# A change to a kernel

A Trainium2 kernel in raw Bass. Each change is traced through the code before it is run; then its result is given, and at the end why.

## The inputs

The reference program's inputs, by name, type and shape:

~~~text
x: float32 [8, 128, 256]
ctx_2048: float32 [8, 128, 256]
mask_BxSxS2_ff0: float32 [8, 128, 128]
mask_BxS2_bk0: bool [8, 128]
g_xattn: float32 [4]
g_ffn: float32 [4]
L0_xattn_ssm_kernel: float32 [16, 256]
L0_xattn_D: float32 [16]
L0_ffn_router_w: float32 [32, 256]
L0_ffn_e_bias: float32 [32]
L0_ffn_W_gate: float32 [32, 256, 128]
L0_ffn_W_up: float32 [32, 256, 128]
L0_ffn_W_down: float32 [32, 128, 256]
L0_ffn_shared_gate: float32 [256, 256]
L0_ffn_shared_up: float32 [256, 256]
L0_ffn_shared_down: float32 [256, 256]
L1_xattn_Wq: float32 [256, 256]
L1_xattn_bq: float32 [256]
L1_xattn_Wkv: float32 [256, 512]
L1_xattn_bkv: float32 [512]
L1_xattn_Wp: float32 [256, 256]
L1_xattn_bp: float32 [256]
L1_ffn_router_w: float32 [16, 256]
L1_ffn_router_bias: float32 [16]
L1_ffn_Wu: float32 [16, 256, 128]
L1_ffn_Wg: float32 [16, 256, 128]
L1_ffn_Wd: float32 [16, 128, 256]
L1_ffn_Su: float32 [1, 256, 256]
L1_ffn_Sg: float32 [1, 256, 256]
L1_ffn_Sd: float32 [1, 256, 256]
L2_xattn_Wq: float32 [256, 256]
L2_xattn_bq: float32 [256]
L2_xattn_Wk: float32 [256, 256]
L2_xattn_bk: float32 [256]
L2_xattn_Wv: float32 [256, 256]
L2_xattn_bv: float32 [256]
L2_ffn_gate_w: float32 [1024, 256]
L2_ffn_gate_b: float32 [1024]
L2_ffn_val_w: float32 [1024, 256]
L2_ffn_val_b: float32 [1024]
L2_ffn_out_w: float32 [256, 1024]
L2_ffn_out_b: float32 [256]
L3_ffn_Wg: float32 [256, 8]
L3_ffn_w1: float32 [8, 256, 1024]
L3_ffn_w2: float32 [8, 1024, 256]
~~~

## The kernel

This version passes the check below. Parts that the changes do not touch are left out, as marked.

~~~python
from contextlib import ExitStack
import concourse.bass as bass
from concourse import mybir
P = 128
NT = 8
T = P * NT
D = 256
DC = D // P
LN_EPS = 1e-5
MAGIC = 12582912.0
F32 = mybir.dt.float32
BF16 = mybir.dt.bfloat16
F16 = mybir.dt.float16
I32 = mybir.dt.int32
U8 = mybir.dt.uint8
ALU = mybir.AluOpType
# ... lines 17 to 22 stand in the diff
    def mark(self, ins):
        self.n += 1
        return ins.then_inc(self.sem, 1)
    def wait(self):
        self.eng.wait_ge(self.sem, self.n)
    def step(self, ins):
        self.mark(ins)
        self.wait()
def build(nc, A, out):
    ctx = ExitStack()
    sems = {}
    def sem(name):
        if name not in sems:
            sems[name] = ctx.enter_context(nc.semaphore(name))
        return sems[name]
    def sb(name, shape, dt=F32):
        return ctx.enter_context(nc.sbuf_tensor(name, shape, dt))
    with ctx:
        psum = ctx.enter_context(nc.psum_tensor("psum", [P, 8 * 512], F32))
        bank = [psum[:, i * 512:(i + 1) * 512] for i in range(8)]
        x = sb("x", [P, NT, D])
        xn = sb("xn", [P, NT, D])
# ... lines 45 to 47 left out
        ident = sb("ident", [P, P])
# ... lines 49 to 51 left out
        onesb = sb("onesb", [P, P], BF16)
        gates = sb("gates", [P, 8])
        tg = sb("tg", [P, 8])
        stats = sb("stats", [P, NT, 6])
        mv = sb("mv", [P, NT, 2])
        std = sb("std", [P, NT])
# ... lines 58 to 65 stand in the diff
            def f32(self, *shape):
                n = 1
                for s in shape:
                    n *= s
                v = self.buf[:, self.at:self.at + n]
                self.at += n
                assert self.at <= self.size, self.at
                return shaped(v, shape)
            def bf16(self, *shape):
                n = 1
                for s in shape:
                    n *= s
                words = (n + 1) // 2
                v = self.buf[:, self.at:self.at + words].bitcast(BF16)
                self.at += words
                assert self.at <= self.size, self.at
                return shaped(v, shape)
            def f16(self, *shape):
                v = self.bf16(*shape)
                return v.bitcast(F16)
# ... lines 86 to 91 left out
        def bcast(ap, axis, n):
            dims = [list(d) for d in ap.ap]
            dims.insert(axis, [0, n])
            return bass.AP(tensor=ap.tensor, offset=ap.offset, ap=dims)
# ... lines 96 to 102 left out
        def tile_stats(seq, tiles):
            merge_stats(seq)
            for t in tiles:
                seq.mark(nc.vector.bn_stats(stats[:, t, :], x[:, t, :]))
            unmerged.extend(tiles)
# ... lines 108 to 180 left out
        def l0x_gpsimd(pool):
# ... lines 182 to 198 left out
            for h in range(H0):
                if h >= KVS:
                    pool.wait_ge(sem("conv_done"), h - KVS + 1)
                for c in range(DC):
                    rows = cTr[:, c, :].rearrange("p (b s) -> p b s", b=NT)[:, :, h * HD0:(h + 1) * HD0]
# ... lines 204 to 234 left out
        def l0x_vector(dve, seq):
            ln_vector(dve, seq, 0)
            dve.wait_ge(sem("xnT_ready"), 4)
            for h in range(H0):
# ... lines 239 to 248 left out
                nc.vector.tensor_reduce(
                    z.rearrange("p c (b s) -> p (c b) s", b=NT)[:, :, h * HD0:(h + 1) * HD0],
                    prod[:, s].rearrange("p c (b j i) -> p (c b) j i", b=NT, j=HD0),
                    AX.X, ALU.add).then_inc(sem("z_ready"), 1)
            dve.wait_ge(sem("tg_ready"), 1)
            for t in range(0, NT, 2):
# ... lines 255 to 258 left out
                seq.mark(nc.vector.scalar_tensor_tensor(x[:, t:t + 2, :].rearrange("p a d -> p (a d)"),
                                                        bank[4 + t // 2][:], tg[:, 0:1],
                                                        x[:, t:t + 2, :].rearrange("p a d -> p (a d)"),
# ... lines 262 to 267 stand in the diff
                self.name, self.E, self.K, self.C, self.gate = name, E, K, C, gate
                self.slots = E * C
                self.y_done = 16 * stores
                self.before = earlier.totals() if earlier else {}
# ... lines 272 to 274 left out
                self.x_dram = nc.dram_tensor(f"{name}_x_dram", [self.slots + K * T, D], F32)
                self.y_dram = nc.dram_tensor(f"{name}_y_dram", [self.slots, D], F32)
# ... lines 277 to 295 left out
                self.idx_from = sb(f"{name}_idx_from", [P, NT, K], I32)
            def sem(self, what):
                return sem(f"moe_{what}")
            def wait(self, eng, what, n):
# ... lines 300 to 306 stand in the diff
                sp.wait_ge(sem("small_consts"), 1)
                sp.dma_start(self.x_dram[0:self.slots, :].rearrange("(g p) d -> p g d", p=P),
                             bcast(zeros[:], 1, self.blocks)).then_inc(self.sem("cleared"), 16)
            def constants(self, pool):
                nc.gpsimd.iota(self.code_base[:], pattern=[[-self.C, self.E]], base=int(self.BIG), channel_multiplier=0,
                               allow_small_or_imprecise_dtypes=True).then_inc(self.sem("consts"), 1)
                nc.gpsimd.iota(self.spare[:], pattern=[[P, NT], [T, self.K]], base=self.slots, channel_multiplier=1,
                               allow_small_or_imprecise_dtypes=True).then_inc(self.sem("consts"), 1)
            def positions_tensor(self, pe, ps):
                E = self.E
                self.wait(pe, "sel_ready", 1)
                pe.wait_ge(sem("small_consts"), 2)
# ... lines 319 to 323 left out
                last.then_inc(self.sem("pos_ready"), 1)
            def slots_vector(self, dve, seq, ps):
                E, K = self.E, self.K
                pos = ps[:, 0:NT * E].rearrange("p (t e) -> p t e", t=NT)
# ... lines 328 to 341 left out
                nc.vector.tensor_tensor(self.idx_to[:], self.idx_f, self.spare[:], ALU.add).then_inc(self.sem("idx_ready"), 1)
                nc.vector.tensor_tensor(self.idx_from[:], self.slot, self.kept, ALU.mult).then_inc(self.sem("idx_ready"), 1)
# ... lines 344 to 354 left out
                            in_=xn[:, t, :], in_offset=None).then_inc(self.sem("scattered"), 16)
            def load_rows_sync(self, sp):
                self.wait(sp, "scattered", 16 * NT * self.K)
                rows = self.x_dram[0:self.slots, :].rearrange("(g p) d -> p g d", p=P)
                for n in range(3):
                    some = slice(self.part * n, min(self.part * (n + 1), self.blocks))
# ... lines 361 to 371 left out
                        last.then_inc(self.sem("rowsT_blocks"), 1)
# ... lines 373 to 380 left out
                        nc.scalar.copy(self.rowsT[:, c, g0 * P:g0 * P + w], bank[2 + n % 2][:, 0:w]).then_inc(self.sem("rowsT_ready"), 1)
# ... lines 382 to 406 left out
                                                       x[:, t, :], ALU.mult, ALU.add).then_inc(self.sem("added"), 1)
# ... lines 408 to 412 left out
        class Dense:
            def __init__(self, name, n, gate, w, loaded, hid, scratch, scale=None, earlier=0, ends=False):
                self.name, self.n, self.gate, self.w, self.loaded = name, n, gate, w, loaded
                self.hid, self.scratch, self.scale, self.earlier = hid, scratch, scale, earlier
                self.ends = ends
            def sem(self, what):
                return sem(f"dense_{what}")
            def wait(self, eng, what, n):
                per_chunk = 4 if what in ("down_done", "x_added") else 2
                eng.wait_ge(self.sem(what), n + per_chunk * self.earlier)
            def up_tensor(self, pe, m):
                w = self.w(m)
                self.loaded(pe, m)
                for half in range(2):
                    u = 2 * m + half
                    if u >= 2:
                        self.wait(pe, "h_ready", u - 1)
                    for j in range(2):
                        for c in range(DC):
                            last = nc.tensor.matmul(bank[2 * half + j][:], w[:, (j * DC + c) * P:(j * DC + c + 1) * P],
                                                    xnT[:, c, half * 512:(half + 1) * 512], start=(c == 0), stop=(c == DC - 1))
                    last.then_inc(self.sem("up_done"), 1)
            def down_tensor(self, pe, m):
                w = self.w(m)
                for half in range(2):
                    self.wait(pe, "h_ready", 2 * m + half + 1)
                    for t2 in range(2):
                        v = 4 * m + 2 * half + t2
                        if v >= 4:
                            self.wait(pe, "x_added", v - 3)
                        for i in range(2):
                            t = half * 4 + t2 * 2 + i
                            last = nc.tensor.matmul(bank[4 + v % 4][:, i * D:(i + 1) * D], self.hid[:, m % 2, t * P:(t + 1) * P],
                                                    w[:, 2 * DC * P:2 * DC * P + D], start=True, stop=True)
                        last.then_inc(self.sem("down_done"), 1)
            def tensor(self, pe):
                for m in range(self.n + 1):
                    if m < self.n:
                        self.up_tensor(pe, m)
                    if m:
                        self.down_tensor(pe, m - 1)
            def scalar(self, act):
                for m in range(self.n):
                    for half in range(2):
                        u = 2 * m + half
                        self.wait(act, "up_done", u + 1)
                        if u >= 2:
                            self.wait(act, "h_ready", u - 1)
                        nc.scalar.activation(self.scratch[:, half, :], bank[2 * half][:], ACT.Silu).then_inc(self.sem("silu_done"), 1)
            def vector(self, dve, seq):
                def up(m):
                    for half in range(2):
                        u = 2 * m + half
                        self.wait(dve, "silu_done", u + 1)
                        if m >= 2:
                            self.wait(dve, "down_done", 4 * (m - 2) + 2 * half + 2)
                        nc.vector.tensor_tensor(self.hid[:, m % 2, half * 512:(half + 1) * 512], self.scratch[:, half, :],
                                                bank[2 * half + 1][:], ALU.mult).then_inc(self.sem("h_ready"), 1)
                def down(m):
                    for v in range(4 * m, 4 * m + 4):
# ... lines 473 to 483 left out
                                                           ALU.mult, ALU.add).then_inc(self.sem("x_added"), 1)
                        else:
                            for i in range(2):
                                ins = nc.vector.scalar_tensor_tensor(x[:, t + i, :], bank[4 + v % 4][:, i * D:(i + 1) * D],
# ... lines 488 to 491 left out
                            ins.then_inc(self.sem("x_added"), 1)
# ... lines 493 to 500 left out
        zeros = sb("zeros", [P, D])
# ... lines 502 to 505 left out
        before = sb("before", [P, P], BF16)
# ... lines 507 to 509 left out
        E0, K0, C0, NG0, TOPG = 32, 4, 40, 8, 3
        GE = E0 // NG0
        r = Region(arena, ARENA)
        moe0 = Moe("moe0", E0, K0, C0, 4, r.f32(E0 * C0 // P, D), r, 4)
# ... lines 514 to 528 left out
        exp_s = r.f32(2, P)
        exp_h = r.f32(2, P)
        exp_hT = r.f32(2, C0)
        y0 = r.f32(E0, D)
        RING0 = 8
# ... lines 534 to 537 left out
        def l0f_sync(sp):
            sp.dma_start(rw0[:], A["l0_router"].rearrange("(c p) e -> p c e", p=P)).then_inc(sem("small_loaded"), 16)
            sp.dma_start(ebias[:], A["l0_ebias"].rearrange("(o n) -> o n", o=1).to_broadcast([P, E0])).then_inc(sem("small_loaded"), 16)
            sp.dma_start(SH0[:], A["l0_shared"].rearrange("m p n -> p m n")).then_inc(sem("small_loaded"), 16)
            moe0.clear_rows(sp)
            for s in range(RING0):
                sp.dma_start(w0[:, s, :], A["l0_experts"][s]).then_inc(sem(f"ring_loaded{s}"), 16)
        def l0f_sync2(sp):
# ... lines 546 to 552 stand in the diff
            nc.gpsimd.memset(zeros[:], 0.0).then_inc(sem("small_consts"), 1)
            nc.gpsimd.affine_select(out=before[:], in_=onesb[:], compare_op=ALU.is_ge, fill=0.0, base=-1,
                                    pattern=[[1, P]], channel_multiplier=-1).then_inc(sem("small_consts"), 1)
            moe0.constants(pool)
            nc.gpsimd.memset(bp2[:], 0.0).then_inc(sem("small_consts"), 1)
            nc.gpsimd.memset(bv4[:], 0.0).then_inc(sem("small_consts"), 1)
            nc.gpsimd.memset(onesf[:], 1.0).then_inc(sem("small_consts"), 1)
            pool.wait_ge(sem("small_consts"), 5)
            nc.gpsimd.affine_select(out=first_row[:], in_=onesf[:], compare_op=ALU.is_ge, fill=0.0, base=0,
                                    pattern=[[0, P]], channel_multiplier=-1).then_inc(sem("small_consts"), 1)
# ... lines 563 to 565 left out
        def l0f_tensor(pe):
# ... lines 567 to 575 left out
            moe0.wait(pe, "idx_ready", 2)
            shared0.tensor(pe)
            l1x_values_tensor(pe)
            moe0.rows_tensor(pe)
            with pe.Fori(0, E0 // RING0) as it:
                def up(s):
                    e = it * RING0 + s
# ... lines 583 to 607 stand in the diff
                    if 1 <= s <= RING0:
# ... lines 609 to 615 stand in the diff
            nc.scalar.activation(scores0.rearrange("p t e -> p (t e)"), bank[4][:, 0:NT * E0], ACT.Sigmoid).then_inc(sem("scores0_ready"), 1)
            shared0.scalar(act)
            l1x_values_scalar(act)
            moe0.rows_scalar(act)
            with act.Fori(0, E0 // RING0) as it:
# ... lines 621 to 635 stand in the diff
            ln_vector(dve, seq, 1)
            dve.wait_ge(sem("scores0_ready"), 1)
            dve.wait_ge(sem("small_loaded"), 16 * 3)
            seq.mark(nc.vector.memset(gval[:, :, NG0:2 * NG0], NONE))
# ... lines 640 to 642 left out
            hi1, lo1, hi2, lo2, top, mid, low, second = gtmp
# ... lines 644 to 658 left out
            nc.vector.tensor_copy(moe0.selb, moe0.sel).then_inc(moe0.sem("sel_ready"), 1)
# ... lines 660 to 668 left out
            moe0.wait(dve, "rowsT_ready", (moe0.blocks + 3) // 4 * DC)
            with dve.Fori(0, E0 // RING0) as it:
                def slots(s):
                    nc.vector.tensor_copy(exp_x[:, s % 4], moe0.rowsT[:, :, bass.ds((it * RING0 + s) * C0, C0)]).then_inc(sem("exp_x_ready"), 1)
                slots(0)
                slots(1)
                for s in range(RING0 + 1):
                    e = it * RING0 + s
# ... lines 677 to 692 stand in the diff
                seq.mark(nc.vector.max(top8[:, t, :], val[:, t, 0:n]))
            seq.wait()
            seq.step(nc.vector.memset(top8[:, :, k:8], NONE))
            for t in range(NT):
# ... lines 697 to 702 stand in the diff
        wq2 = sb("wq2", [P, DC, D])
        wkv2 = sb("wkv2", [P, DC, 2 * D])
# ... lines 705 to 722 left out
        rv.at = RING0 * 768
# ... lines 724 to 735 left out
        r.at = overlay
        SRING2, ESLOTS2, RSLOTS2 = 3, 3, 5
        LAG2, TURN_LAG2, COPY_LAG2 = 6, 4, 3
        HALF_BASE = 1024.0
# ... lines 740 to 746 stand in the diff
        def turned_by_tensor(n):
# ... lines 748 to 754 left out
        def l1x_sync(sp):
            sp.wait_ge(sem("small_consts"), 4)
# ... lines 757 to 765 left out
        def l1x_gpsimd(pool):
            nc.gpsimd.memset(minus_base[:], -HALF_BASE).then_inc(sem("small_consts"), 1)
            nc.gpsimd.memset(identh[:], 0.0).then_inc(sem("small_consts"), 1)
# ... lines 769 to 774 stand in the diff
            nc.gpsimd.memset(qz2_words[ROWS:P, 0], 0.0).then_inc(sem("pads2_ready"), 1)
# ... lines 776 to 797 left out
                sp.wait_ge(sem("values2_done"), n - RSLOTS2 + 1)
# ... lines 799 to 875 left out
                last.then_inc(sem("values2_done"), 1)
            U = H2 * NT
            pe.wait_ge(sem("small_consts"), 9)
# ... lines 879 to 886 left out
            pe.wait_ge(sem("small_consts"), 6)
# ... lines 888 to 895 left out
                    last.then_inc(sem("proj2_done"), 1)
# ... lines 897 to 932 left out
                    act.wait_ge(sem("values2_done"), n - RSLOTS2 + 1)
# ... lines 934 to 954 left out
        def take2(dve, seq, j, dst, first, n, banks=4):
# ... lines 956 to 1020 left out
                dve.wait_ge(sem("values2_done"), GH2 * NT * (g + 1))
# ... lines 1022 to 1038 left out
                dve.wait_ge(sem("proj2_done"), b + 1)
# ... lines 1040 to 1044 left out
        def small_softmax_vector(dve, seq, n, E, ps, shifted, probs, mx, total):
# ... lines 1046 to 1048 left out
            nc.vector.tensor_tensor(shifted, lg, bcast(mx, 2, E), ALU.subtract).then_inc(sem("router_shifted"), 1)
# ... lines 1050 to 1056 left out
        def router_tensor(pe, E, w, ps):
            for t in range(NT):
                for c in range(DC):
# ... lines 1060 to 1069 stand in the diff
        total3 = r.f32(NT)
# ... lines 1071 to 1134 stand in the diff
        r = Region(arena, ARENA)
        r.at = 19 * 1024
# ... lines 1137 to 1159 left out
        class Attention:
            def __init__(self, name, gate, q, k, v, earlier):
                self.name, self.gate, self.q, self.k, self.v, self.earlier = name, gate, q, k, v, earlier
            def sem(self, what):
                return sem(f"attn_{what}")
            def wait(self, eng, what, n):
                per_run = NT if what in ("p_ready", "out_done") else 2
                eng.wait_ge(self.sem(what), n + per_run * self.earlier)
# ... lines 1168 to 1183 left out
            def scalar(self, act):
                for b in range(NT):
                    self.wait(act, "nmax_ready", b // 4 + 1)
                    nc.scalar.activation(p4[:, b, :], s4[:, b, :], ACT.Exp, bias=nmax4[:, b:b + 1],
                                         accum_out=sum4[:, b:b + 1]).then_inc(self.sem("p_ready"), 1)
                for i in range(2):
                    self.wait(act, "p_blocks", i + 1)
                    nc.scalar.copy(pT4[:, 4 * i:4 * i + 4, :].rearrange("p b q -> p (b q)"), bank[6 + i]).then_inc(self.sem("pT_ready"), 1)
            def vector(self, dve, seq, mask, offset=None, valid=None):
# ... lines 1193 to 1205 left out
                for b in range(NT):
# ... lines 1207 to 1210 left out
                    seq.mark(nc.vector.scalar_tensor_tensor(x[:, b, :], bank[b // 2][:, b % 2 * D:(b % 2 + 1) * D], coef4[:, b:b + 1],
                                                            x[:, b, :], ALU.mult, ALU.add))
                seq.wait()
                tile_stats(seq, (NT - 2, NT - 1))
# ... lines 1215 to 1221 stand in the diff
                             (bv4[0:1, :], A["l2_bv"].rearrange("(o n) -> o n", o=1))):
                sp.dma_start(dst, src).then_inc(sem("l2x_loaded"), 16)
        def l2x_sync2(sp):
            shared0.wait(sp, "down_done", 8)
            for j, name in enumerate(("l2_wq", "l2_wk", "l2_wv")):
                sp.dma_start(wx4[:, j], A[name].rearrange("(c p) n -> p c n", p=P)).then_inc(sem("l2x_loaded"), 16)
        L2X_LOADS = 16 * 8
        def l2x_tensor(pe):
# ... lines 1230 to 1239 left out
            for t in range(NT):
                if t % 2 == 0:
                    pe.wait_ge(sem("qk4_ready"), t // 2 + 1)
                ps = bank[t // 2][:, t % 2 * D:(t % 2 + 1) * D]
# ... lines 1244 to 1270 left out
        NW = DC * HID
# ... lines 1272 to 1276 left out
        r.at = 14 * 1024
# ... lines 1278 to 1289 left out
        r.at = 10 * 1024
# ... lines 1291 to 1314 left out
        def split3(seq, part, left, src):
# ... lines 1316 to 1319 left out
            return nc.vector.tensor_copy(part(2), left)
        def bias5_vector(dve, seq):
            dve.wait_ge(sem("l2f_bias_loaded"), 32)
            seq.mark(nc.vector.memset(invT5, 0.0))
# ... lines 1324 to 1331 stand in the diff
        def wabs_scalar(act):
# ... lines 1333 to 1336 left out
                nc.scalar.activation(wjunk5, w5[:, j, :], ACT.Abs, accum_out=wabs5[:, j:j + 1]).then_inc(sem("wabs_done"), 1)
# ... lines 1338 to 1344 stand in the diff
            for j in range(3):
                seq.mark(nc.vector.tensor_scalar(w5[:, j, :], w5[:, j, :], igam5[:, j:j + 1], 1.0, ALU.mult, ALU.min))
# ... lines 1347 to 1350 left out
            for j in range(3):
                nc.vector.tensor_scalar(w5q[:, j, :], w5[:, j, :], MAGIC, None, ALU.subtract).then_inc(sem("w5q_ready"), 1)
        def l2f_tensor(pe):
# ... lines 1354 to 1366 left out
            def up(t):
# ... lines 1368 to 1386 left out
            def down(t):
                pe.wait_ge(sem("hqT5_ready"), t + 1)
                if t == 0:
                    pe.wait_ge(sem("w5q_ready"), 3)
                if t >= 2:
                    pe.wait_ge(sem("y5_ready"), t - 1)
                for c in range(HC):
                    last = nc.tensor.matmul(bank[6 + t % 2][:, 0:D], hqT5[:, t % 2, c * P:(c + 1) * P],
                                            w5q[:, 2, c * D:(c + 1) * D], start=(c == 0), stop=(c == HC - 1))
                last.then_inc(sem("down5_done"), 1)
# ... lines 1397 to 1426 left out
        def gam_vector(dve, seq):
            dve.wait_ge(sem("wsum_done"), 1)
            seq.step(nc.vector.tensor_scalar(gam5[:], bank[0][:, 0:3], 1.0 / (D * HID), 1e-5, ALU.mult, ALU.max))
            nc.vector.reciprocal(igam5[:], gam5[:]).then_inc(sem("gam5_ready"), 1)
# ... lines 1431 to 1504 left out
        E7, K7, C7, FF7 = 8, 2, 320, 1024
        FC7 = FF7 // P
        JT7 = [(0, P), (P, P), (2 * P, C7 - 2 * P)]
        rw7 = sb("rw7", [P, DC, E7])
# ... lines 1509 to 1515 stand in the diff
        total7 = r.f32(NT)
        val7 = r.f32(NT, E7 + 8)
        top7 = r.f32(NT, 8)
        rep7 = r.f32(NT, E7 + 8)
        h7 = r.f32(2, FC7, C7)
        y7 = r.f32(2, 3, D)
        def l3f_sync(sp):
            sp.wait_ge(sem("small_loaded"), 16 * 5)
            sp.dma_start(rw7[:], A["l3_router"].rearrange("(c p) e -> p c e", p=P)).then_inc(sem("small_loaded"), 16)
# ... lines 1525 to 1578 left out
            nc.vector.tensor_copy(moe7.selb, moe7.sel).then_inc(moe7.sem("sel_ready"), 1)
# ... lines 1580 to 1594 left out
        def l3f_gpsimd2(pool):
# ... lines 1596 to 1604 left out
            for i in range(2):
                pool.wait_ge(sem(f"y7_stored{i}"), 32 * (E7 // 2))
# ... lines 1607 to 1609 left out
        def _(sp):
# ... lines 1611 to 1613 left out
            l0f_sync2(sp)
# ... lines 1615 to 1624 stand in the diff
                tiles = slice(half * NT // 2, (half + 1) * NT // 2)
# ... lines 1626 to 1629 left out
        def _(pool):
            l0x_gpsimd(pool)
            l0f_gpsimd(pool)
# ... lines 1633 to 1638 stand in the diff
        @block.scalar
# ... lines 1640 to 1717 left out
~~~

## The check

Each version is built for the chip and then run in the instruction-level simulator with its race detector on. The run must end, and the outputs must be finite and agree with the reference within bounds. A version can fail by a data race, a semaphore race, a deadlock, NaN or inf, wrong values, a read of memory that it has not written, or a refusal by the build. The simulator fills memory that was never written with NaN and refuses most reads of bytes that still belong to an earlier tile.

## Change 1, to the kernel above

~~~diff
--- before.py
+++ after.py
@@ -17,6 +17,7 @@
 ACT = mybir.ActivationFunctionType
 AX = mybir.AxisListType
 ARENA = 25 * 1024
+WRING = 10 * 1024
 class Chain:
     def __init__(self, eng, sem):
         self.eng, self.sem, self.n = eng, sem, 0
@@ -58,8 +59,9 @@
         rstd = sb("rstd", [P, NT])
         newt = sb("newt", [P, NT])
         var_eps = sb("var_eps", [P, NT])
-        arena = sb("arena", [P, ARENA])
-        wring = sb("wring", [P, 10 * 1024])
+        both = sb("both", [P, ARENA + WRING])
+        arena = both[:, 0:ARENA]
+        wring = both[:, ARENA:ARENA + WRING]
         class Region:
             def __init__(self, buf, size):
                 self.buf, self.at, self.size = buf, 0, size
@@ -262,6 +264,8 @@
                                                         ALU.mult, ALU.add))
             seq.wait()
             tile_stats(seq, (NT - 2, NT - 1))
+        def added_up(before, **counts):
+            return {what: before.get(what, 0) + n for what, n in counts.items()}
         class Moe:
             BIG = 8192.0
             def __init__(self, name, E, K, C, gate, rows_buf, r, stores, earlier=None):
@@ -300,7 +304,7 @@
                 eng.wait_ge(self.sem(what), n + self.before.get(what, 0))
             def totals(self):
                 groups = (self.blocks + 3) // 4 * DC
-                return dict(consts=2, sel_ready=1, pos_ready=1, idx_ready=2, cleared=16, scattered=16 * NT * self.K,
+                return added_up(self.before, consts=2, sel_ready=1, pos_ready=1, idx_ready=2, cleared=16, scattered=16 * NT * self.K,
                             rowsT_blocks=groups, rowsT_ready=groups, y_stored=self.y_done, added=NT * self.K,
                             **{f"part{n}_loaded": 16 for n in range(3)}, **{f"gathered{n}": 16 * (NT * self.K // 8) for n in range(8)})
             def clear_rows(self, sp):
@@ -546,7 +550,7 @@
             moe0.load_rows_sync(sp)
             with sp.Fori(1, E0 // RING0) as it:
                 for s in range(RING0):
-                    sp.wait_ge(sem("w0_used"), (it - 1) * RING0 + s + 1)
+                    sp.wait_ge(sem("block_down_done"), (it - 1) * RING0 + s + 1)
                     sp.dma_start(w0[:, s, :], A["l0_experts"][bass.ds(it * RING0 + s, 1)].rearrange("o p n -> p (o n)"))\
                       .then_inc(sem(f"ring_loaded{s}"), 16)
         def l0f_gpsimd(pool):
@@ -583,25 +587,25 @@
                     pe.wait_ge(sem(f"ring_loaded{s}"), (it + 1) * 16)
                     pe.wait_ge(sem("exp_x_ready"), e + 1)
                     if s >= 2:
-                        pe.wait_ge(sem("h0_ready"), e - 1)
+                        pe.wait_ge(sem("block_h_ready"), e - 1)
                     w = w0[:, s, 0:2 * DC * P].rearrange("p (j c n) -> p j c n", j=2, c=DC)
                     for c in range(DC):
                         last = nc.tensor.matmul(bank[s % 2][0:C0, 0:2 * P].rearrange("p (j n) -> p j n", j=2), exp_x[:, s % 4, c, :],
                                                 w[:, :, c, :], start=(c == 0), stop=(c == DC - 1))
-                    last.then_inc(sem("up0_done"), 1)
+                    last.then_inc(sem("block_up_done"), 1)
                 def turn(s):
                     e = it * RING0 + s
-                    pe.wait_ge(sem("h0_ready"), e + 1)
+                    pe.wait_ge(sem("block_h_ready"), e + 1)
                     if s >= 2:
-                        pe.wait_ge(sem("hT0_ready"), e - 1)
-                    nc.tensor.transpose(bank[4 + s % 2][:, 0:P], exp_h[:, s % 2, :], ident[:]).then_inc(sem("h0_turned"), 1)
+                        pe.wait_ge(sem("block_hT_ready"), e - 1)
+                    nc.tensor.transpose(bank[4 + s % 2][:, 0:P], exp_h[:, s % 2, :], ident[:]).then_inc(sem("block_h_turned"), 1)
                 def down(s):
                     e = it * RING0 + s
-                    pe.wait_ge(sem("hT0_ready"), e + 1)
+                    pe.wait_ge(sem("block_hT_ready"), e + 1)
                     if s >= 2:
-                        pe.wait_ge(sem("y0_ready"), e - 1)
+                        pe.wait_ge(sem("block_y_ready"), e - 1)
                     nc.tensor.matmul(bank[2 + s % 2][0:C0, 0:D], exp_hT[:, s % 2, :], w0[:, s, 2 * DC * P:2 * DC * P + D],
-                                     start=True, stop=True).then_inc(sem("w0_used"), 1)
+                                     start=True, stop=True).then_inc(sem("block_down_done"), 1)
                 for s in range(RING0 + 2):
                     if s < RING0:
                         up(s)
@@ -609,7 +613,7 @@
                         turn(s - 1)
                     if s >= 2:
                         down(s - 2)
-                pe.wait_ge(sem("y0_ready"), it * RING0 + RING0)
+                pe.wait_ge(sem("block_y_ready"), it * RING0 + RING0)
         def l0f_scalar(act):
             ln_scalar(act, 1)
             act.wait_ge(sem("router0_done"), 1)
@@ -621,15 +625,15 @@
                 for s in range(RING0 + 2):
                     e = it * RING0 + s
                     if s < RING0:
-                        act.wait_ge(sem("up0_done"), e + 1)
+                        act.wait_ge(sem("block_up_done"), e + 1)
                         if s >= 2:
-                            act.wait_ge(sem("h0_ready"), e - 1)
-                        nc.scalar.activation(exp_s[0:C0, s % 2, :], bank[s % 2][0:C0, 0:P], ACT.Silu).then_inc(sem("silu0_done"), 1)
+                            act.wait_ge(sem("block_h_ready"), e - 1)
+                        nc.scalar.activation(exp_s[0:C0, s % 2, :], bank[s % 2][0:C0, 0:P], ACT.Silu).then_inc(sem("block_silu_done"), 1)
                     if s >= 2:
-                        act.wait_ge(sem("w0_used"), e - 1)
+                        act.wait_ge(sem("block_down_done"), e - 1)
                         nc.scalar.copy(y0[0:C0, bass.ds(e - 2, 1), :].rearrange("p o d -> p (o d)"), bank[2 + s % 2][0:C0, 0:D])\
-                          .then_inc(sem("y0_ready"), 1)
-                act.wait_ge(sem("y0_ready"), it * RING0 + RING0)
+                          .then_inc(sem("block_y_ready"), 1)
+                act.wait_ge(sem("block_y_ready"), it * RING0 + RING0)
                 act.dma_start(moe0.y_dram[bass.ds(it * RING0 * C0, RING0 * C0), :].rearrange("(e c) d -> c e d", c=C0),
                               y0[0:C0, bass.ds(it * RING0, RING0), :]).then_inc(moe0.sem("y_stored"), 16)
         def l0f_vector(dve, seq):
@@ -677,16 +681,16 @@
                     if s + 2 < RING0:
                         slots(s + 2)
                     if s < RING0:
-                        dve.wait_ge(sem("silu0_done"), e + 1)
+                        dve.wait_ge(sem("block_silu_done"), e + 1)
                         if s >= 2:
-                            dve.wait_ge(sem("h0_turned"), e - 1)
+                            dve.wait_ge(sem("block_h_turned"), e - 1)
                         nc.vector.tensor_tensor(exp_h[0:C0, s % 2, :], exp_s[0:C0, s % 2, :], bank[s % 2][0:C0, P:2 * P], ALU.mult)\
-                          .then_inc(sem("h0_ready"), 1)
+                          .then_inc(sem("block_h_ready"), 1)
                     if s:
-                        dve.wait_ge(sem("h0_turned"), e)
+                        dve.wait_ge(sem("block_h_turned"), e)
                         if s >= 3:
-                            dve.wait_ge(sem("w0_used"), e - 2)
-                        nc.vector.tensor_copy(exp_hT[:, (s - 1) % 2, :], bank[4 + (s - 1) % 2][:, 0:C0]).then_inc(sem("hT0_ready"), 1)
+                            dve.wait_ge(sem("block_down_done"), e - 2)
+                        nc.vector.tensor_copy(exp_hT[:, (s - 1) % 2, :], bank[4 + (s - 1) % 2][:, 0:C0]).then_inc(sem("block_hT_ready"), 1)
             combine0_vector(dve, seq)
         def top_mask(seq, val, top8, rep, n, k, mask):
             for t in range(NT):
@@ -697,6 +701,8 @@
                 seq.mark(nc.vector.match_replace(rep[:, t, :], top8[:, t, :], val[:, t, :], TAKEN))
             seq.wait()
             seq.step(nc.vector.tensor_scalar(mask, rep[:, :, 0:n], TAKEN, None, ALU.is_equal))
+        NB3 = 31
+        block_no = sb("block_no", [1, NB3])
         H2, HD2 = 16, 16
         ROWS = 64
         LN255 = 5.541263545158426
@@ -740,7 +746,7 @@
         e2 = r.f32(ESLOTS2, T)
         r2 = [r.f16(T) for _ in range(RSLOTS2)]
         rT2 = [r.f16(T) for _ in range(RSLOTS2)]
-        o2 = r.f32(NT, D)
+        o2 = xn[:]
         oT2 = Region(arena, ARENA).f32(DC, T)
         def bf(i):
             return bank[i].bitcast(BF16)
@@ -769,6 +775,8 @@
             pool.wait_ge(sem("small_consts"), 8)
             nc.gpsimd.affine_select(out=identh[:], in_=identh[:], compare_op=ALU.not_equal, fill=1.0, base=0,
                                     pattern=[[-1, P]], channel_multiplier=1).then_inc(sem("small_consts"), 1)
+            nc.gpsimd.iota(block_no[:], pattern=[[1, NB3]], base=0, channel_multiplier=0,
+                           allow_small_or_imprecise_dtypes=True).then_inc(sem("small_consts"), 1)
             moe0.wait(pool, "added", NT * K0)
             nc.gpsimd.memset(qa2.rearrange("p t h r -> p (t h) r")[:, :, 3 * HD2:ROWS], 0.0).then_inc(sem("pads2_ready"), 1)
             pool.wait_ge(sem("pads2_ready"), 1)
@@ -1060,10 +1068,17 @@
                     last = nc.tensor.matmul(ps[:, t * E:(t + 1) * E], xnT[:, c, t * P:(t + 1) * P], w[:, c, :],
                                             start=(c == 0), stop=(c == DC - 1))
             last.then_inc(sem("router_logits"), 1)
-        E3, N3 = 16, 18
+        E3, K3, WN3 = 16, 2, 768
         rw3 = sb("rw3", [P, DC, E3])
         rbias3 = sb("rbias3", [P, E3])
-        r = Region(arena, ARENA)
+        W3_AT = ARENA + 13 * WN3 - E3 * WN3
+        w3 = both[:, W3_AT:W3_AT + E3 * WN3]
+        r = Region(arena, W3_AT)
+        rows3 = r.f32(NB3, D)
+        at = r.at
+        y3 = r.f32(NB3, D)
+        hid3 = arena[:, at:at + 2 * T].rearrange("p (m n) -> p m n", m=2)
+        scr3 = arena[:, at + 2 * T:at + 2 * T + 1024].rearrange("p (m n) -> p m n", m=2)
         probs3 = r.f32(NT, E3)
         shifted3 = r.f32(NT, E3)
         mx3 = r.f32(NT)
@@ -1071,64 +1086,236 @@
         val3 = r.f32(NT, E3 + 8)
         top3 = r.f32(NT, 8)
         rep3 = r.f32(NT, E3 + 8)
-        mix3 = r.f32(NT, E3)
-        hid3 = r.f32(2, T)
-        scr3 = r.f32(2, 512)
-        W3 = 10 * 1024 // 768
-        w3_at = [(RING0 + s) % W3 for s in range(W3)]
-        def w3(m):
-            a = w3_at[m % W3] * 768
-            return wring[:, a:a + 768]
-        def loaded3(pe, m):
-            slot = w3_at[m % W3]
-            pe.wait_ge(sem(f"ring_loaded{slot}"), 16 * (m // W3 + 1 + (E0 // RING0 if slot < RING0 else 0)))
-        def scale3(m, t):
-            return mix3[:, t, m:m + 1] if m < E3 else tg[:, 5:6]
-        dense3 = Dense("dense3", N3, 5, w3, loaded3, hid3, scr3, scale=scale3, earlier=2, ends=True)
+        sel3 = r.f32(NT, E3)
+        selb3 = r.bf16(NT, E3)
+        weight3 = r.f32(NT, E3)
+        code3 = r.f32(NT, E3)
+        code3_8 = r.f32(NT, 8)
+        kcode3 = r.f32(NT, K3)
+        match3 = r.f32(NT, K3, E3)
+        kweight3 = r.f32(NT, K3)
+        scan3 = r.f32(2, 8 + E3)
+        base3 = r.f32(E3)
+        ended3 = r.f32(NB3, E3)
+        owner3 = r.f32(NB3)
+        sh3 = r.f32(2, WN3)
+        xT3 = r.f32(4, DC, P)
+        s3 = r.f32(2, P)
+        h3 = r.f32(2, P)
+        hT3 = r.f32(2, P)
+        idx3 = sb("idx3", [P, NT, K3], I32)
+        w3_offset = sb("w3_offset", [1, NB3], I32)
+        def shared3_loaded(pe, m):
+            pe.wait_ge(sem("shared3_loaded"), 32)
+        shared3 = Dense("shared3", 2, 5, lambda m: sh3[:, m, :], shared3_loaded, hid3, scr3, earlier=2)
+        class Grouped:
+            PARTS = ((0, 3), (3, 15), (15, NB3))
+            def __init__(self, earlier):
+                self.before = earlier.totals()
+                self.x_dram = nc.dram_tensor("grouped_x_dram", [NB3 * P, D], F32)
+                self.y_dram = nc.dram_tensor("grouped_y_dram", [NB3 * P, D], F32)
+            def sem(self, what):
+                return sem(f"moe_{what}")
+            def wait(self, eng, what, n):
+                eng.wait_ge(self.sem(what), n + self.before.get(what, 0))
+            def totals(self):
+                return added_up(self.before, consts=0, sel_ready=1, pos_ready=1, idx_ready=1, cleared=16 * 16, scattered=16 * NT * K3,
+                                rowsT_blocks=NB3, rowsT_ready=NB3, y_stored=16 * NB3, added=NT * K3,
+                                **{f"part{n}_loaded": 16 for n in range(3)}, **{f"gathered{n}": 16 * (NT * K3 // 8) for n in range(8)})
+        moe3 = Grouped(moe0)
+        def block_wait(eng, what, n):
+            eng.wait_ge(sem(f"block_{what}"), E0 + n)
         def l1f_sync(sp):
             sp.wait_ge(sem("small_loaded"), 16 * 3)
             sp.dma_start(rw3[:], A["l1_router"].rearrange("(c p) e -> p c e", p=P)).then_inc(sem("small_loaded"), 16)
             sp.dma_start(rbias3[:], A["l1_rbias"].rearrange("(o n) -> o n", o=1).to_broadcast([P, E3])).then_inc(sem("small_loaded"), 16)
-        def l1f_weights_sync(sp, m):
-            sp.dma_start(w3(m), A["l1_experts"][m]).then_inc(sem(f"ring_loaded{w3_at[m % W3]}"), 16)
         def l1f_sync2(sp):
             sp.wait_ge(sem("v2_blocks"), 2)
             sp.wait_ge(sem("qkT2_blocks"), H2 // 2)
+            rows = moe3.x_dram.rearrange("(g p) d -> p g d", p=P)
             for n in range(H2 * NT):
                 if not turned_by_tensor(n):
                     l1x_turn_sync(sp, n)
-                if n % 8 == 7 and n // 8 < W3:
-                    l1f_weights_sync(sp, n // 8)
-            for m in range(W3, N3):
-                dense3.wait(sp, "down_done", 4 * (m - W3) + 4)
-                l1f_weights_sync(sp, m)
+                if n % 8 == 3:
+                    some = slice(n // 8 * 2, min(n // 8 * 2 + 2, NB3))
+                    sp.dma_start(rows[:, some, :], bcast(zeros[:], 1, some.stop - some.start)).then_inc(moe3.sem("cleared"), 16)
+                if n % 8 == 7:
+                    sp.dma_start(w3[:, n // 8 * WN3:(n // 8 + 1) * WN3], A["l1_experts"][n // 8]).then_inc(sem("w3_loaded"), 16)
+            sp.wait_ge(sem("values2_done"), H2 * NT)
+            for m in range(2):
+                sp.dma_start(sh3[:, m, :], A["l1_experts"][E3 + m]).then_inc(sem("shared3_loaded"), 16)
+            moe3.wait(sp, "scattered", 16 * NT * K3)
+            for n, (lo, hi) in enumerate(moe3.PARTS):
+                sp.dma_start(rows3[:, lo:hi, :], rows[:, lo:hi, :]).then_inc(moe3.sem(f"part{n}_loaded"), 16)
+            for b in range(NB3):
+                block_wait(sp, "y_ready", b + 1)
+                sp.dma_start(moe3.y_dram[b * P:(b + 1) * P, :], y3[:, b, :]).then_inc(moe3.sem("y_stored"), 16)
         def l1f_tensor(pe):
             ln_tensor(pe, 3)
             pe.wait_ge(sem("xnT_ready"), 16)
             pe.wait_ge(sem("small_loaded"), 16 * 5)
             router_tensor(pe, E3, rw3, bank[6])
-            dense3.tensor(pe)
+            shared3.up_tensor(pe, 0)
+            ps = bank[5]
+            moe3.wait(pe, "sel_ready", 1)
+            nc.tensor.matmul(ps[:, 0:NT * E3], before[:], selb3.rearrange("p t e -> p (t e)"),
+                             start=True, stop=False, skip_group_check=True)
+            for j in range(NT):
+                last = nc.tensor.matmul(ps[:, (j + 1) * E3:(NT + 1) * E3], onesb[:], bcast(selb3[:, j, :], 1, NT - j),
+                                        start=False, stop=(j == NT - 1), skip_group_check=True)
+            last.then_inc(moe3.sem("pos_ready"), 1)
+            shared3.up_tensor(pe, 1)
+            moe3.wait(pe, "idx_ready", 1)
+            shared3.down_tensor(pe, 0)
+            shared3.down_tensor(pe, 1)
+            pe.wait_ge(sem("map3_ready"), 1)
+            starts = [pe.value_load(w3_offset[0:1, b:b + 1], min_val=0, max_val=(E3 - 1) * WN3) for b in range(NB3)]
+            pe.wait_ge(sem("w3_loaded"), 16 * E3)
+            def turn_rows(b):
+                for n, (lo, hi) in enumerate(moe3.PARTS):
+                    if b == lo:
+                        moe3.wait(pe, f"part{n}_loaded", 16)
+                if b >= 2:
+                    moe3.wait(pe, "rowsT_ready", b - 1)
+                for c in range(DC):
+                    last = nc.tensor.transpose(bank[2 + b % 2][:, c * P:(c + 1) * P], rows3[:, b, c * P:(c + 1) * P], ident[:])
+                last.then_inc(moe3.sem("rowsT_blocks"), 1)
+            def up(b):
+                moe3.wait(pe, "rowsT_ready", b + 1)
+                if b >= 2:
+                    block_wait(pe, "h_ready", b - 1)
+                w = w3[:, bass.ds(starts[b], WN3)][:, 0:2 * D].rearrange("p (j c n) -> p j c n", j=2, c=DC)
+                for c in range(DC):
+                    last = nc.tensor.matmul(bank[b % 2][:, 0:2 * P].rearrange("p (j n) -> p j n", j=2), xT3[:, b % 4, c, :],
+                                            w[:, :, c, :], start=(c == 0), stop=(c == DC - 1))
+                last.then_inc(sem("block_up_done"), 1)
+            def turn_h(b):
+                block_wait(pe, "h_ready", b + 1)
+                if b >= 2:
+                    block_wait(pe, "hT_ready", b - 1)
+                nc.tensor.transpose(bank[4 + b % 2][:, 0:P], h3[:, b % 2, :], ident[:]).then_inc(sem("block_h_turned"), 1)
+            def down(b):
+                block_wait(pe, "hT_ready", b + 1)
+                if b >= 2:
+                    block_wait(pe, "y_ready", b - 1)
+                w = w3[:, bass.ds(starts[b], WN3)][:, 2 * D:3 * D]
+                nc.tensor.matmul(bank[6 + b % 2][:, 0:D], hT3[:, b % 2, :], w, start=True, stop=True).then_inc(sem("block_down_done"), 1)
+            shared3.wait(pe, "x_added", 8)
+            turn_rows(0)
+            turn_rows(1)
+            for b in range(NB3 + 2):
+                if b < NB3:
+                    up(b)
+                if b + 2 < NB3:
+                    turn_rows(b + 2)
+                if 1 <= b <= NB3:
+                    turn_h(b - 1)
+                if b >= 2:
+                    down(b - 2)
             wsum_tensor(pe)
         def l1f_scalar(act):
             ln_scalar(act, 3)
             small_softmax_scalar(act, 1, shifted3, probs3)
-            dense3.scalar(act)
+            shared3.scalar(act)
+            def copy_rows(b):
+                moe3.wait(act, "rowsT_blocks", b + 1)
+                if b >= 4:
+                    block_wait(act, "up_done", b - 3)
+                nc.scalar.copy(xT3[:, b % 4].rearrange("p c t -> p (c t)"), bank[2 + b % 2][:, 0:DC * P]).then_inc(moe3.sem("rowsT_ready"), 1)
+            copy_rows(0)
+            copy_rows(1)
+            for b in range(NB3):
+                block_wait(act, "up_done", b + 1)
+                if b >= 2:
+                    block_wait(act, "h_ready", b - 1)
+                nc.scalar.activation(s3[:, b % 2, :], bank[b % 2][:, 0:P], ACT.Silu).then_inc(sem("block_silu_done"), 1)
+                if b + 2 < NB3:
+                    copy_rows(b + 2)
+            moe3.wait(act, "y_stored", 16 * NB3)
             wabs_scalar(act)
         def l1f_vector(dve, seq):
             ln_vector(dve, seq, 3)
             dve.wait_ge(sem("small_loaded"), 16 * 5)
             small_softmax_vector(dve, seq, 1, E3, bank[6], shifted3, probs3, mx3, total3)
             seq.mark(nc.vector.memset(val3[:, :, E3:E3 + 8], NONE))
+            seq.mark(nc.vector.memset(scan3[:, :, 0:8], 0.0))
             seq.step(nc.vector.tensor_tensor(val3[:, :, 0:E3], bank[6][:, 0:NT * E3].rearrange("p (t e) -> p t e", t=NT),
                                              bcast(rbias3[:], 1, NT), ALU.add))
-            top_mask(seq, val3, top3, rep3, E3, 2, mix3)
-            seq.step(nc.vector.tensor_tensor(mix3, mix3, probs3, ALU.mult))
-            seq.step(nc.vector.tensor_reduce(total3, mix3, AX.X, ALU.add))
+            top_mask(seq, val3, top3, rep3, E3, K3, sel3)
+            nc.vector.tensor_copy(selb3, sel3).then_inc(moe3.sem("sel_ready"), 1)
+            seq.step(nc.vector.tensor_tensor(weight3, sel3, probs3, ALU.mult))
+            seq.step(nc.vector.tensor_reduce(total3, weight3, AX.X, ALU.add))
             seq.step(nc.vector.reciprocal(total3, total3))
-            seq.step(nc.vector.scalar_tensor_tensor(mix3, mix3, tg[:, 5:6], bcast(total3, 2, E3), ALU.mult, ALU.mult))
+            seq.step(nc.vector.scalar_tensor_tensor(weight3, weight3, tg[:, 5:6], bcast(total3, 2, E3), ALU.mult, ALU.mult))
+            moe3.wait(dve, "pos_ready", 1)
+            pos = bank[5][:, 0:NT * E3].rearrange("p (t e) -> p t e", t=NT)
+            count = bank[5][:, NT * E3:(NT + 1) * E3]
+            first, second = scan3[:, 0, :], scan3[:, 1, :]
+            seq.step(nc.vector.tensor_scalar(first[:, 8:], count, 63.5, 1.0 / P, ALU.add, ALU.mult))
+            seq.step(nc.vector.tensor_scalar(first[:, 8:], first[:, 8:], MAGIC, MAGIC, ALU.add, ALU.subtract))
+            for shift in (1, 2, 4, 8):
+                seq.step(nc.vector.tensor_tensor(second[:, 8:], first[:, 8:], first[:, 8 - shift:8 + E3 - shift], ALU.add))
+                first, second = second, first
+            seq.step(nc.vector.tensor_scalar(base3, first[:, 7:7 + E3], -float(P), Moe.BIG, ALU.mult, ALU.add))
+            seq.step(nc.vector.scalar_tensor_tensor(code3, pos, -1.0, bcast(base3, 1, NT), ALU.mult, ALU.add))
+            seq.step(nc.vector.tensor_tensor(code3, code3, sel3, ALU.mult))
+            for t in range(NT):
+                seq.mark(nc.vector.max(code3_8[:, t, :], code3[:, t, :]))
+            seq.wait()
+            seq.step(nc.vector.tensor_copy(kcode3, code3_8[:, :, 0:K3]))
+            nc.vector.tensor_scalar(idx3[:], kcode3, -1.0, Moe.BIG, ALU.mult, ALU.add).then_inc(moe3.sem("idx_ready"), 1)
+            dve.wait_ge(sem("small_consts"), 10)
+            seq.step(nc.vector.tensor_tensor(ended3[0:1], bcast(first[0:1, 8:], 1, NB3), bcast(block_no[:], 2, E3), ALU.is_le))
+            seq.step(nc.vector.tensor_reduce(owner3[0:1], ended3[0:1], AX.X, ALU.add))
+            nc.vector.tensor_scalar(w3_offset[:], owner3[0:1], E3 - 1.0, float(WN3), ALU.min, ALU.mult).then_inc(sem("map3_ready"), 1)
+            seq.step(nc.vector.tensor_tensor(match3, bcast(code3, 2, K3), bcast(kcode3, 3, E3), ALU.is_equal))
+            seq.step(nc.vector.tensor_tensor(match3, match3, bcast(weight3, 2, K3), ALU.mult))
+            seq.step(nc.vector.tensor_reduce(kweight3, match3, AX.X, ALU.add))
+            shared3.vector(dve, seq)
+            for b in range(NB3 + 2):
+                if b < NB3:
+                    block_wait(dve, "silu_done", b + 1)
+                    if b >= 2:
+                        block_wait(dve, "h_turned", b - 1)
+                    nc.vector.tensor_tensor(h3[:, b % 2, :], s3[:, b % 2, :], bank[b % 2][:, P:2 * P], ALU.mult).then_inc(sem("block_h_ready"), 1)
+                if 1 <= b <= NB3:
+                    m = b - 1
+                    block_wait(dve, "h_turned", m + 1)
+                    if m >= 2:
+                        block_wait(dve, "down_done", m - 1)
+                    nc.vector.tensor_copy(hT3[:, m % 2, :], bank[4 + m % 2][:, 0:P]).then_inc(sem("block_hT_ready"), 1)
+                if b >= 2:
+                    m = b - 2
+                    block_wait(dve, "down_done", m + 1)
+                    nc.vector.tensor_copy(y3[:, m, :], bank[6 + m % 2][:, 0:D]).then_inc(sem("block_y_ready"), 1)
+            for n in range(NT * K3):
+                t, k = n // K3, n % K3
+                moe3.wait(dve, f"gathered{n % 8}", 16 * (n // 8 + 1))
+                if k:
+                    moe3.wait(dve, "added", n)
+                nc.vector.scalar_tensor_tensor(x[:, t, :], rows3[:, n, :], kweight3[:, t, k:k + 1], x[:, t, :],
+                                               ALU.mult, ALU.add).then_inc(moe3.sem("added"), 1)
+                if k:
+                    moe3.wait(dve, "added", n + 1)
+                    tile_stats(seq, (t,))
+            gam_vector(dve, seq)
             bias5_vector(dve, seq)
-            dense3.vector(dve, seq)
-            gam_vector(dve, seq)
+        def l1f_gpsimd(pool):
+            moe3.wait(pool, "idx_ready", 1)
+            moe3.wait(pool, "cleared", 16 * 16)
+            for t in range(NT):
+                for k in range(K3):
+                    nc.gpsimd.indirect_dma_start(
+                        out=moe3.x_dram[:, :], out_offset=bass.IndirectOffsetOnAxis(ap=idx3[:, t, k:k + 1], axis=0),
+                        in_=xn[:, t, :], in_offset=None).then_inc(moe3.sem("scattered"), 16)
+            moe3.wait(pool, "y_stored", 16 * NB3)
+            for n in range(NT * K3):
+                t, k = n // K3, n % K3
+                if n >= 8:
+                    moe3.wait(pool, "added", n - 7)
+                nc.gpsimd.indirect_dma_start(
+                    out=rows3[:, n, :], out_offset=None, in_=moe3.y_dram[:, :],
+                    in_offset=bass.IndirectOffsetOnAxis(ap=idx3[:, t, k:k + 1], axis=0)).then_inc(moe3.sem(f"gathered{n % 8}"), 16)
         wx4 = SH0[:].rearrange("p m n -> p (m n)").rearrange("p (j c n) -> p j c n", j=3, c=DC)
         bqk4 = sb("bqk4", [P, 2, DC])
         HID = 4 * D
@@ -1215,7 +1402,7 @@
         attn4 = Attention("attn4", 2, qT4, kT4, v4, 0)
         attn6 = Attention("attn6", 3, xnT[:], cT[:], ctok[:], 1)
         def l2x_sync(sp):
-            sp.wait_ge(sem("proj2_done"), 4)
+            block_wait(sp, "y_ready", NB3)
             for dst, src in ((mask4, A["mask4"].rearrange("b q k -> q b k")),
                              (mask6u, A["mask6"].rearrange("(o b) k -> o (b k)", o=1).to_broadcast([P, NT * P])),
                              (bqk4[:, 0, :], A["l2_bq"]), (bqk4[:, 1, :], A["l2_bk"]),
@@ -1324,8 +1511,7 @@
             nc.vector.memset(biasT5, 0.0).then_inc(sem("bias5_split"), 1)
             split3(seq, lambda i: bias5_parts[:, i], bias5_left[:], bias5[:]).then_inc(sem("bias5_split"), 1)
         def l2f_sync2(sp):
-            assert w3_at[(N3 - 1) % W3] * 768 >= 3 * NW and all(w3_at[m % W3] * 768 >= 3 * NW for m in range(W3, N3))
-            dense3.wait(sp, "down_done", 4 * W3)
+            block_wait(sp, "y_ready", NB3)
             for j, name in enumerate(("l2_gate_w", "l2_val_w", "l2_out_w")):
                 sp.dma_start(w5[:, j, :].rearrange("p (c n) -> p c n", n=HID if j < 2 else D),
                              A[name].rearrange("(c p) n -> p c n", p=P)).then_inc(sem(f"w5_loaded{j}"), 16)
@@ -1338,7 +1524,7 @@
         def wsum_tensor(pe):
             pe.wait_ge(sem("wabs_done"), 3)
             pe.wait_ge(sem("small_consts"), 6)
-            dense3.wait(pe, "h_ready", 2 * N3)
+            block_wait(pe, "h_ready", NB3)
             nc.tensor.matmul(bank[0][:, 0:3], onesf[:], wabs5[:], start=True, stop=True).then_inc(sem("wsum_done"), 1)
         def ternary_vector(dve, seq):
             dve.wait_ge(sem("gam5_ready"), 1)
@@ -1509,7 +1695,7 @@
         WN7 = DC * FF7 + FC7 * D
         w7 = wring[:, 0:2 * WN7].rearrange("p (s n) -> p s n", s=2)
         r = Region(arena, ARENA)
-        moe7 = Moe("moe7", E7, K7, C7, 7, r.f32(E7 * C7 // P, D), r, 0, earlier=moe0)
+        moe7 = Moe("moe7", E7, K7, C7, 7, r.f32(E7 * C7 // P, D), r, 0, earlier=moe3)
         probs7 = r.f32(NT, E7)
         shifted7 = r.f32(NT, E7)
         mx7 = r.f32(NT)
@@ -1615,10 +1801,10 @@
             l2f_bias_sync(sp)
             l1f_sync(sp)
             l1f_sync2(sp)
+            l2f_sync2(sp)
             l2x_sync(sp)
             l2x_sync2(sp)
             l2f_sync(sp)
-            l2f_sync2(sp)
             l3f_sync(sp)
             l3f_sync2(sp)
             for half in range(2):
@@ -1633,6 +1819,7 @@
             l0f_gpsimd2(pool)
             l1x_gpsimd(pool)
             l1x_rounds_gpsimd(pool)
+            l1f_gpsimd(pool)
             l3x_gpsimd(pool)
             l3f_gpsimd(pool)
             l3f_gpsimd2(pool)
~~~

### Trace

1. Hunks in order.
- WRING; `both` [P, 35840] replaces `arena` and `wring`, which become slices of it.
- `added_up`; `Moe.totals` becomes cumulative.
- moe0's `w0_used`, `up0_done`, `h0_ready`, `h0_turned`, `hT0_ready`, `y0_ready`, `silu0_done` become `block_*`.
- `block_no` [1,31] with an iota on the pool, which raises `small_consts`.
- `o2` moves from the arena to `xn`.
- Layer 1's dense run over 18 experts becomes a two-chunk `shared3` plus 31 grouped blocks: `w3`, `rows3`, `y3`, `idx3`, `w3_offset`, PSUM banks 0 to 7, `moe_*` and `block_*` semaphores, two DRAM tensors.
- `l2x_sync`, `l2f_sync2` and `wsum_tensor` wait on `block_*`; moe7 counts from moe3; `l2f_sync2` moves ahead of `l2x_sync`; `l1f_gpsimd` joins the pool queue.

2. Space. `both` is 25600 + 10240 = 35840 words, the old sum. New tensors: `block_no` 124 B, `idx3` 64 B, `w3_offset` 124 B; growth is small. `W3_AT` = 25600 + 9984 - 12288 = 23296, and `w3` ends at 35584, inside 35840. Region: `rows3` 7936 and `y3` 7936 give 15872. Through `rep3` 16592, `kcode3` 17120, `kweight3` 17392, `owner3` 17983, `sh3` 19519, `xT3` 20543, `hT3` 21311. The assert limit is 23296, so it holds. `hid3` and `scr3` end at 7936 + 2048 + 1024 = 11008, inside `y3`.

3. Does loading `w3` overwrite live attention data? Experts 0 to 2 go to arena words 23296 to 25600, from n=7 on; experts 3 to 15 go to wring 0 to 9984. `o2 = xn[:]` gives 2048 words back to the arena. The lines placing the other attention buffers are left out, so the top of that region cannot be added up. Old slots 0 to 12 covered the same wring words behind the same `v2_blocks` and `qkT2_blocks` waits. No printed line shows an overlap.

4. `o2` as `xn`: the earlier readers of `xn` include moe0's scatter and the transposes of layer 1's norm. `o2` is written only after values, which use q made from that norm. The next norm's `xn` follows the projection, whose result enters x. The order is causal.

5. Semaphore counts. moe0 leaves every `block_*` at 32, since E0=32 with one increment per expert; `block_wait` adds 32. moe0's `totals`: consts 2, idx_ready 2, cleared 16, y_stored 64, added 32, gathered 64 each. moe3 adds 0, 1, 256, 496, 16 and 32. `idx_ready` has one increment in `l1f_vector`, matching 1. Clears: n = 3, 11, ..., 123 give 16 DMAs; the last covers block 30 only. 16*16 agrees. `w3_loaded` has 16 DMAs, and PE waits for 256. The Trainium skill warns that DMAs sharing a semaphore can meet an intermediate wait early; these waits ask for the full total. `gathered{n%8}` is reused only after `added` n-7, which follows DVE's wait for gather n-8.

6. `small_consts`: zeros 1, before 2, bp2 3, bv4 4, onesf 5, first_row 6, minus_base 7, identh 8, its select 9, block_no 10. DVE's wait for 10 matches.

7. Positions. The first matmul (start) writes bank 5 columns 0:128. j=0 writes 16:144 with start False; columns 128:144 have clear bits after the start and are overwritten, and later j add. The Trainium skill's PSUM page states this overwrite-or-add rule. Column group 8 becomes the total count. Bank 5 is next written by `shared3.down_tensor`, after PE's `idx_ready` wait, and `code3` has by then read pos.

8. Arithmetic. Blocks = round((count+63.5)/128): 0 gives 0, 1 gives 1 (0.504), 128 gives 1 (1.496), 129 gives 2. The worst sum over 16 experts with 2048 pairs is 31 = NB3. Shifts 1, 2, 4, 8 read into columns 0:8, zeroed in both rows; after four swaps the result is in row 0. `first[:, 7:23]` is the exclusive sum. code = 8192 - 128*start - pos is at least 8192-3967, above zero, so the top two of eight are the selected pair; idx = 8192 - code. owner = number of ends <= b, capped at 15; offset at most 11520, and 11520+768 = 12288 stays in bounds. Idle blocks read cleared rows, so they are zero and finite.

9. DVE chains: each dependent op follows a `seq.step`, a `seq.wait()` or another covering wait. `scan3` memset is marked before the next step. `idx3` and `w3_offset` read stepped sources. PSUM enters as one input per op. Legal on these counts.

10. shared3 order. PE: up(0), positions, up(1) which needs `h_ready` 1, `idx_ready`, down(0), down(1). DVE reaches `shared3.vector` after `pos_ready`, raised before up(1), and `small_consts` 10 from the pool, so there is no cycle. `sh3` is loaded after `values2_done` 128. Whether DVE still reads attention data at words 17983 to 19519 then lies in left-out lines. `hid3` readers finish before `down_done`, which DVE awaits before its x adds and thus before any `y3` write.

11. Block loop, b=0: up(0) needs rowsT_ready 1, from `copy_rows(0)` after `turn_rows(0)`. b=1: turn_h(0) needs h_ready 1. b=10: up needs h_ready 9 (DVE trip 8), turn_rows(12) needs rowsT_ready 11, turn_h(9) needs h_ready 10 (trip 9), down(8) needs hT_ready 9 (trip 9) and y_ready 7 (trip 8). DVE trip 9 needs silu 10, h_turned 8 and 9, and down_done 8, all from PE trips up to 9. b=32: only down(30). No cycle.

12. Buffer reuse: `xT3[b%4]` is rewritten after up_done b-3, so up(b-4) is done. `s3` and bank b%2 follow h_ready b-1. `h3` follows h_turned b-1. `hT3` follows down_done m-1. Bank 4+b%2 follows hT_ready, bank 6+b%2 follows y_ready, bank 2+b%2 follows rowsT_ready. PE enters after x_added 8, so the shared readers of banks 0 to 7 are done.

13. DRAM: scatters wait for cleared 256; row loads wait for all 256 scattered; each y store waits for its own y_ready; gathers wait for all 496 y_stored. A gather rewrites `rows3[n]` for n up to 15, after all transposes. `kweight3` was stepped long before. The add at k=1 waits for the k=0 add; `tile_stats` waits for n+1.

14. Tail. `w5` loads over wring only after y_ready 31, hence after all downs. SP then serves `wabs_scalar`, which waits for y_stored, so scratch over `y3` would be safe. wsum waits on wabs, gam on wsum; the moved `l2f_sync2` lets SP load `w5` before layer 2, so no cycle. `l2x_sync` writes from 19456 up; `kweight3`, still read, ends at 17392, and `xT3`, `h3` and `hT3` are finished. `wjunk5`'s place is left out.

15. Dynamic operands: PE holds 31 `value_load` results across the loop. `map3_ready` orders the loads. How many registers the builder allows is not stated; the Trainium skill does not say. That is a residual risk of refusal, not a finding.

16. Weighing: no fault appears in the printed lines. Residual doubts are the arena tail, `sh3`'s early load and the 31 registers. The riskiest new access is the dynamic read of `w3`, closed by `pe.wait_ge(sem("w3_loaded"), 16 * E3)` and the cap at E3 - 1. The forecast is a pass.

Verdict before the run: it passes the check (chance of passing: 68 in 100).

### Result

The version passed the check. It also gave the right result on a Trainium2 chip.

## Why change 1 passed

A near version failed with a semaphore race:

~~~text
SemaphoreRace: DVE (I-10263) waits for semaphore $155 moe_gathered0 >= 80, which can be met by Pool (I-1505) (incremented it to 80) and also by Pool (I-1529) (incremented it to 96): on hardware the wait may pass after either.
~~~

From that version to this one:

~~~diff
--- before.py
+++ after.py
@@ -1312,4 +1312,6 @@
             for n in range(NT * K3):
                 t, k = n // K3, n % K3
+                if n >= 8:
+                    moe3.wait(pool, "added", n - 7)
                 nc.gpsimd.indirect_dma_start(
                     out=rows3[:, n, :], out_offset=None, in_=moe3.y_dram[:, :],
~~~

The place most easily broken is the final gather. The pool issues 16 indirect DMAs that raise only eight semaphores, `gathered{n % 8}`. `moe0` leaves each at 64, so DVE's first wait on `moe_gathered0` is for 80. Gather n=0 brings it to 80 and gather n=8 to 96.

The near version lacked `if n >= 8: moe3.wait(pool, "added", n - 7)`. Nothing then held gather 8 until DVE had passed its wait for 80. The message names this: the wait `>= 80` can be met by Pool I-1505 (to 80) and by Pool I-1529 (to 96).

In the passing version gather 8 waits for `added` 32 + 1. That increment comes from the n=0 add, which stands behind DVE's wait for 80. The same holds up to n=15, which waits for `added` 8 beyond the base, the n=7 add. Each semaphore therefore has one DMA in flight.

The deciding rule comes from the message: a wait must not be satisfiable by an increment that it did not count, unless that increment is ordered after the wait or after the increments that the wait counted. The Trainium skill's DMA page gives the physical reason: two DMAs in flight that share one semaphore can fill each other's count before the first has fully landed. The near version on a chip: not run.

The trace in hindsight. The forecast was right. Step 5 decided it: "reused only after `added` n-7, which follows DVE's wait for gather n-8", the exact property the near version lacked. Recounted: base 64, then 80 and 96; `moe3` adds 32 per gather semaphore.

Steps 3, 10 and 14 left open the arena top, `sh3`'s early load and `wjunk5`, all resting on left-out lines; step 15 left open the builder's handling of 31 `value_load` results. The pass settles that the build accepts those registers and that the detector saw no race in those overlaps. The chip run gave the right result, which alone does not prove that no overlap is possible there. Step 16 named the `w3` read as riskiest; the near version's message points to the gathers instead.

To carry over. When a DMA loop cycles through a few completion semaphores, and a consumer waits for the count of each use rather than only for the full total, check that the issuing queue waits, before reusing one, for the completion of its previous use or for work that follows the consumer's wait on that use. Verify it with the first reused index and the inherited base count.
